# Tail-tile row layout without zero padding, et-pad memset moved to GpSimd, and a reordered step schedule

A Trainium2 kernel in raw Bass, reviewed for correctness before it was run.

## The reference

~~~python
import numpy as np
import jax
import jax.numpy as jnp
def _softmax(x, axis=-1):
    return jax.nn.softmax(x, axis=axis)
def _gelu(x):
    return jax.nn.gelu(x, approximate=True)
def _silu(x):
    return jax.nn.silu(x)
def _sigmoid(x):
    return jax.nn.sigmoid(x)
def _layernorm(x, axis=-1, eps=1e-05):
    m = jnp.mean(x, axis=axis, keepdims=True)
    v = jnp.var(x, axis=axis, keepdims=True)
    return (x - m) / jnp.sqrt(v + eps)
def _scatter_add(tgt, idx, src, axis=0):
    return tgt.at[idx].add(src)
def _segment_sum(src, seg, n):
    return jax.ops.segment_sum(src, seg, n)
kernel_name = 'mk_rec_standalone_d1_rec_r8_511c1a'
def setup_inputs(seed: int=0):
    np.random.seed(seed)
    _w = jnp.asarray
    def _rec_inputs():
        import jax
        import jax.numpy as jnp
        _rk = jax.random.key(seed)
        r_x_dense = -0.00338568 + 1.0005 * jax.random.normal(jax.random.fold_in(_rk, 1), (512, 13), jnp.float32)
        r_x_sparse = jnp.stack([jax.random.randint(jax.random.fold_in(jax.random.fold_in(_rk, 2), 0), (512,), 6, 49999, jnp.int32), jax.random.randint(jax.random.fold_in(jax.random.fold_in(_rk, 2), 1), (512,), 4, 49989, jnp.int32), jax.random.randint(jax.random.fold_in(jax.random.fold_in(_rk, 2), 2), (512,), 0, 49999, jnp.int32), jax.random.randint(jax.random.fold_in(jax.random.fold_in(_rk, 2), 3), (512,), 0, 49991, jnp.int32), jax.random.randint(jax.random.fold_in(jax.random.fold_in(_rk, 2), 4), (512,), 1, 49996, jnp.int32), jax.random.randint(jax.random.fold_in(jax.random.fold_in(_rk, 2), 5), (512,), 1, 6250, jnp.int32), jax.random.randint(jax.random.fold_in(jax.random.fold_in(_rk, 2), 6), (512,), 0, 49994, jnp.int32), jax.random.randint(jax.random.fold_in(jax.random.fold_in(_rk, 2), 7), (512,), 6, 49999, jnp.int32), jax.random.randint(jax.random.fold_in(jax.random.fold_in(_rk, 2), 8), (512,), 0, 6250, jnp.int32), jax.random.randint(jax.random.fold_in(jax.random.fold_in(_rk, 2), 9), (512,), 5, 49999, jnp.int32), jax.random.randint(jax.random.fold_in(jax.random.fold_in(_rk, 2), 10), (512,), 2, 49994, jnp.int32), jax.random.randint(jax.random.fold_in(jax.random.fold_in(_rk, 2), 11), (512,), 5, 49997, jnp.int32), jax.random.randint(jax.random.fold_in(jax.random.fold_in(_rk, 2), 12), (512,), 0, 49999, jnp.int32), jax.random.randint(jax.random.fold_in(jax.random.fold_in(_rk, 2), 13), (512,), 1, 49998, jnp.int32), jax.random.randint(jax.random.fold_in(jax.random.fold_in(_rk, 2), 14), (512,), 1, 49994, jnp.int32), jax.random.randint(jax.random.fold_in(jax.random.fold_in(_rk, 2), 15), (512,), 2, 6250, jnp.int32), jax.random.randint(jax.random.fold_in(jax.random.fold_in(_rk, 2), 16), (512,), 4, 49999, jnp.int32), jax.random.randint(jax.random.fold_in(jax.random.fold_in(_rk, 2), 17), (512,), 0, 6250, jnp.int32), jax.random.randint(jax.random.fold_in(jax.random.fold_in(_rk, 2), 18), (512,), 1, 49998, jnp.int32), jax.random.randint(jax.random.fold_in(jax.random.fold_in(_rk, 2), 19), (512,), 1, 49998, jnp.int32), jax.random.randint(jax.random.fold_in(jax.random.fold_in(_rk, 2), 20), (512,), 2, 49998, jnp.int32), jax.random.randint(jax.random.fold_in(jax.random.fold_in(_rk, 2), 21), (512,), 2, 49995, jnp.int32), jax.random.randint(jax.random.fold_in(jax.random.fold_in(_rk, 2), 22), (512,), 3, 49998, jnp.int32), jax.random.randint(jax.random.fold_in(jax.random.fold_in(_rk, 2), 23), (512,), 2, 49997, jnp.int32), jax.random.randint(jax.random.fold_in(jax.random.fold_in(_rk, 2), 24), (512,), 9, 6250, jnp.int32), jax.random.randint(jax.random.fold_in(jax.random.fold_in(_rk, 2), 25), (512,), 2, 49993, jnp.int32)], axis=1)
        return (r_x_dense, r_x_sparse)
    r_x_dense, r_x_sparse = _rec_inputs()
    def _L0_rec_setup():
        import jax, jax.numpy as jnp
        import numpy as np
        N_DENSE = 13
        N_FIELDS = 26
        VOCAB = 6250
        K = 64
        BATCH = 2048
        HID = N_FIELDS * (N_FIELDS - 1) // 2 + N_FIELDS * K + N_DENSE
        key = jax.random.key(seed)
        ks = jax.random.split(key, 7)
        x_dense = jax.random.normal(ks[0], (BATCH, N_DENSE), dtype=jnp.float32)
        x_sparse = jax.random.randint(ks[1], (BATCH, N_FIELDS), 0, VOCAB)
        lim_e = np.sqrt(6.0 / (VOCAB + K))
        emb_tables = jax.random.uniform(ks[2], (N_FIELDS, VOCAB, K), minval=-lim_e, maxval=lim_e, dtype=jnp.float32)
        lim1 = np.sqrt(1.0 / HID)
        w1 = jax.random.uniform(ks[3], (HID, HID), minval=-lim1, maxval=lim1, dtype=jnp.float32)
        b1 = jax.random.uniform(ks[4], (HID,), minval=-lim1, maxval=lim1, dtype=jnp.float32)
        w2 = jax.random.uniform(ks[5], (HID, 1), minval=-lim1, maxval=lim1, dtype=jnp.float32)
        b2 = jax.random.uniform(ks[6], (1,), minval=-lim1, maxval=lim1, dtype=jnp.float32)
        return {'x_dense': x_dense, 'x_sparse': x_sparse, 'emb_tables': emb_tables, 'w1': w1, 'b1': b1, 'w2': w2, 'b2': b2}
    _L0_rec_all = _L0_rec_setup()
    _L0_rec_in = {k: v for k, v in _L0_rec_all.items() if k in ('emb_tables', 'w1', 'b1', 'w2', 'b2')}
    del _L0_rec_all
    return {'r_x_dense': r_x_dense, 'r_x_sparse': r_x_sparse, 'L0_rec_emb_tables': _L0_rec_in['emb_tables'], 'L0_rec_w1': _L0_rec_in['w1'], 'L0_rec_b1': _L0_rec_in['b1'], 'L0_rec_w2': _L0_rec_in['w2'], 'L0_rec_b2': _L0_rec_in['b2']}
def reference(r_x_dense, r_x_sparse, L0_rec_emb_tables, L0_rec_w1, L0_rec_b1, L0_rec_w2, L0_rec_b2):
    import jax
    import jax.numpy as jnp
    def _L0_rec_ref(x_dense, x_sparse, emb_tables, w1, b1, w2, b2):
        import jax, jax.numpy as jnp
        import numpy as np
        N_DENSE = 13
        N_FIELDS = 26
        VOCAB = 6250
        K = 64
        BATCH = 2048
        HID = N_FIELDS * (N_FIELDS - 1) // 2 + N_FIELDS * K + N_DENSE
        B = x_dense.shape[0]
        field_idx = jnp.arange(N_FIELDS)
        sparse_embed = emb_tables[field_idx[None, :], x_sparse]
        z = sparse_embed.reshape(B, N_FIELDS * K)
        gram = jnp.einsum('bik,bjk->bij', sparse_embed, sparse_embed)
        iu, ju = jnp.triu_indices(N_FIELDS, k=1)
        inner = gram[:, iu, ju]
        dnn_in = jnp.concatenate([x_dense, z, inner], axis=-1)
        h = jax.nn.relu(dnn_in @ w1 + b1)
        out = jax.nn.sigmoid(h @ w2 + b2)
        return out
    y = _L0_rec_ref(r_x_dense, r_x_sparse, L0_rec_emb_tables, L0_rec_w1, L0_rec_b1, L0_rec_w2, L0_rec_b2)
    return y
_drawn_inputs = setup_inputs
def setup_inputs(seed=0):
    import zlib
    import numpy as np
    out = dict(_drawn_inputs(seed))
    spreads = {}
    factors = {'r_x_dense': 5.492,
     'L0_rec_emb_tables': 8.0,
     'L0_rec_w1': 6.258,
     'L0_rec_b1': 8.0,
     'L0_rec_w2': 7.857}
    for name, (base, spread) in spreads.items():
        noise = np.random.default_rng([zlib.crc32(name.encode()), seed]).standard_normal(out[name].shape)
        drawn = base * np.exp(spread * noise) if base else spread * noise
        out[name] = jnp.asarray(drawn.astype(out[name].dtype))
    for name, factor in factors.items():
        out[name] = (out[name] * factor).astype(out[name].dtype)
    return out
~~~

## The kernel before

This version passed the check below.

~~~python
from contextlib import ExitStack
import concourse.bass as bass
from concourse import mybir
ALU = mybir.AluOpType
ACT = mybir.ActivationFunctionType
AX = mybir.AxisListType
F32 = mybir.dt.float32
F32R = mybir.dt.float32r
I32 = mybir.dt.int32
U32 = mybir.dt.uint32
P = 128
BATCH, DENSE, FIELDS, VOCAB, K = 512, 13, 26, 6250, 64
PAIRS = FIELDS * (FIELDS - 1) // 2
HID = DENSE + FIELDS * K + PAIRS
BT = BATCH // P
ZT = FIELDS // 2
ROWS_G = FIELDS * FIELDS
HALF = FIELDS // 2
BLOCK_A = [9, 9, 7]
INNER = [n * HALF for n in BLOCK_A]
IT = len(BLOCK_A)
DENSE_AT = 96
NT = ZT + IT
KROWS = [P] * ZT + INNER[:-1] + [DENSE_AT + DENSE + 1]
CHUNKS = [[(0, 502), (502, 500)], [(1002, 500), (1502, 500)]]
HALF_AT = [0, 1002]
HALF_W = [1002, 1000]
HW = max(HALF_W)
RAW = 5
HL = 5
GROUPS = P // 4
PER_BANK = 4
ROUNDS = GROUPS // PER_BANK
AUX = 6
LEAD = 3
WARM = 16
FETCH = 7
PIECES = ([(0, t, h) for t in range(ZT) for h in (0, 1)]
          + [(0, t, h) for h in (1, 0) for t in range(ZT, NT)]
          + [(1, t, 1) for t in range(NT)] + [(2, t, 0) for t in range(NT)])
PIECE = {key: n for n, key in enumerate(PIECES)}
CELLS = {(0, 0): {0: 0, 1: 4}, (0, 1): {0: 2},
         (1, 1): {1: 0, 2: 4, 3: 2},
         (2, 0): {2: 0, 3: 4}}
RINGED = [n for n, (ph, t, h) in enumerate(PIECES) if t < ZT]
def products(ph, t):
    return [("product", PIECE[ph, t, h], bt) for h in ((0, 1) if ph == 0 else (2 - ph,)) for bt in CELLS[ph, h]]
def inner_products(ph, h, bt):
    return [("product", PIECE[ph, t, h], bt) for t in range(ZT, NT)]
def mixed(a, b):
    out = []
    for n in range(max(len(a), len(b))):
        out += a[n:n + 1] + b[n:n + 1]
    return out
def make_steps():
    def gram(bt):
        return [("gram", bt, rnd) for rnd in range(ROUNDS)]
    todo = [("transpose", 0, 0)]
    for t in range(ZT - 1):
        p = products(0, t)
        todo += p[:-1] + [("transpose", 0, t + 1)] + p[-1:]
    p = products(0, ZT - 1)
    todo += p[:1] + gram(0) + [("bounce", 0)] + p[1:] + gram(1)
    todo += [("bounce", 1), ("constants",), ("inner", 0)]
    todo += mixed(inner_products(0, 1, 0) + inner_products(0, 0, 0), [("transpose", 1, t) for t in range(4)])
    todo += [("inner", 1)] + mixed(inner_products(0, 0, 1), [("transpose", 1, t) for t in (4, 5)])
    for t in range(7):
        p = products(1, t)
        todo += p[:-1] + [("transpose", 1, t + 6)] + p[-1:]
    p = [s for t in range(7, ZT) for s in products(1, t)]
    todo += mixed(p[:8], gram(2)) + [("bounce", 2)] + mixed(p[8:16], gram(3)) + [("bounce", 3), ("inner", 2)] + p[16:]
    todo += inner_products(1, 1, 1) + inner_products(1, 1, 2) + [("inner", 3)] + inner_products(1, 1, 3)
    todo += [s for t in range(NT) for s in products(2, t)]
    steps, begun, split, loaded = [], 0, 0, 0
    left = [len(CELLS[ph, h]) for ph, t, h in PIECES]
    bounced = False
    for step in todo:
        if step[0] == "product":
            begun = max(begun, step[1])
        while True:
            if (split < min(begun + LEAD, len(PIECES) - 1) + 1 and (split < HL or left[split - HL] == 0)
                    and (bounced or split not in INNER_FIRST)
                    and (split not in RINGED or RINGED.index(split) < loaded)):
                steps.append(("split", split))
                split += 1
            elif (loaded < len(RINGED) and RINGED[loaded] <= begun + FETCH
                  and (loaded < RAW or RINGED[loaded - RAW] < split)):
                steps.append(("load", loaded))
                loaded += 1
            else:
                break
        steps.append(step)
        if step[0] == "product":
            left[step[1]] -= 1
        bounced = bounced or step[0] == "bounce"
    return steps
INNER_FIRST = [n for n, (ph, t, h) in enumerate(PIECES) if ph == 0 and t >= ZT]
STEPS = make_steps()
PRODUCTS = [s[1:] for s in STEPS if s[0] == "product"]
TRANSPOSES = [s[1:] for s in STEPS if s[0] == "transpose"]
SPLITS = [s for s in STEPS if s[0] in ("transpose", "inner")]
GRAMS = [s[1:] for s in STEPS if s[0] == "gram"]
AUX_USES = [[s for s in STEPS if s[0] in ("transpose", "gram") and s[2] % 2 == b] for b in range(2)]
COMPLETE = {}
for _k, (_n, _bt) in enumerate(PRODUCTS):
    if PIECES[_n][1] == NT - 1:
        COMPLETE[_k] = (PIECES[_n][0], CELLS[PIECES[_n][0], PIECES[_n][2]][_bt])
DRAINS = list(COMPLETE.values())
def split_count(bt, t):
    return SPLITS.index(("transpose", bt // 2, t) if t < ZT else ("inner", bt)) + 1
def transposed_count(pair, t):
    return TRANSPOSES.index((pair, t)) + 1
def gram_count(bt, rnd, b=None):
    through = GRAMS[:GRAMS.index((bt, rnd)) + 1]
    return len([g for g in through if b is None or g[1] % 2 == b])
def products_through(n):
    return max(k for k, p in enumerate(PRODUCTS) if p[0] == n) + 1
def build(nc, x_dense, x_sparse, emb, w1, b1, w2, b2, w_rows, out, gram_dram):
    with ExitStack() as ctx:
        def sb(name, shape, dt):
            return ctx.enter_context(nc.sbuf_tensor(name, shape, dt))
        def sem(name):
            return ctx.enter_context(nc.semaphore(name))
        x_idx = sb("x_idx", [P, BT, FIELDS], I32)
        field_base = sb("field_base", [P, BT, FIELDS], I32)
        wrap = sb("wrap", [P, BT, FIELDS], F32)
        wrapped = sb("wrapped", [P, BT, FIELDS], F32)
        clamped = sb("clamped", [P, BT, FIELDS], F32)
        row_idx = sb("row_idx", [P, BT, FIELDS], U32)
        w_row_idx = sb("w_row_idx", [P, IT], U32)
        dense = sb("dense", [P, BT, DENSE + 1], F32)
        ones = sb("ones", [P, P], F32)
        ident = sb("ident", [P, P], F32)
        E = sb("E", [P, ZT, 2, 2, K], F32)
        ET = sb("ET", [P, GROUPS, 4, 32], F32)
        G = sb("G", [P, FIELDS, P], F32)
        x_in = sb("x_in", [P, BT, IT, P], F32)
        x_hi = sb("x_hi", [P, NT, BATCH], F32R)
        x_lo = sb("x_lo", [P, NT, BATCH], F32R)
        w_raw = sb("w_raw", [P, RAW, HW], F32)
        w_in = sb("w_in", [P, IT, HID], F32)
        w_hi = sb("w_hi", [P, HL, HW], F32R)
        w_lo = sb("w_lo", [P, HL, HW], F32R)
        w2_all = sb("w2_all", [P, HID], F32)
        b2_all = sb("b2_all", [P, 1], F32)
        parts = sb("parts", [P, BT, 4], F32)
        logit = sb("logit", [P, BT], F32)
        result = sb("result", [P, BT], F32)
        bank = [ctx.enter_context(nc.psum_tensor(f"bank{n}", [P, 512], F32)) for n in range(8)]
        idx_landed = sem("idx_landed")
        base_ready = sem("base_ready")
        idx_step = sem("idx_step")
        idx_ready = sem("idx_ready")
        w_row_idx_landed = sem("w_row_idx_landed")
        bias_landed = sem("bias_landed")
        consts_landed = sem("consts_landed")
        dense_landed = sem("dense_landed")
        ones_ready = sem("ones_ready")
        ident_ready = sem("ident_ready")
        et_pad_ready = sem("et_pad_ready")
        x_in_zero = sem("x_in_zero")
        w_in_zero = sem("w_in_zero")
        dense_ones = sem("dense_ones")
        w_in_landed = sem("w_in_landed")
        e_landed = [sem(f"e_landed{t}") for t in range(ZT)]
        w_landed = [sem(f"w_landed{n}") for n in range(RAW)]
        dense_transposed = sem("dense_transposed")
        dense_copied = sem("dense_copied")
        e_transposed = sem("e_transposed")
        et0_ready = sem("et0_ready")
        et1_ready = sem("et1_ready")
        x_hi_ready = sem("x_hi_ready")
        x_split = sem("x_split")
        w_hi_ready = sem("w_hi_ready")
        w_split = sem("w_split")
        products_done = sem("products_done")
        drained = sem("drained")
        gram_done = sem("gram_done")
        g_copied = [sem(f"g_copied{b}") for b in range(2)]
        g_stored = sem("g_stored")
        x_in_landed = [sem(f"x_in_landed{bt}") for bt in range(BT)]
        logit_ready = sem("logit_ready")
        result_ready = sem("result_ready")
        out_stored = sem("out_stored")
        emb_rows = emb.rearrange("f v k -> (f v) k")
        z_rows = w1[DENSE:DENSE + FIELDS * K, :].rearrange("(t p) n -> t p n", p=P)
        def w_source(n):
            ph, t, h = PIECES[n]
            if t < ZT:
                return w_raw[0:P, RINGED.index(n) % RAW, 0:HALF_W[h]]
            return w_in[0:KROWS[t], t - ZT, HALF_AT[h]:HALF_AT[h] + HALF_W[h]]
        def w_parts(n):
            ph, t, h = PIECES[n]
            return (w_hi[0:KROWS[t], n % HL, 0:HALF_W[h]], w_lo[0:KROWS[t], n % HL, 0:HALF_W[h]])
        def x_parts(pair, t):
            b = slice(2 * pair * P, (2 * pair + 2) * P)
            return x_hi[:, t, b], x_lo[:, t, b]
        def x_inner_parts(bt):
            b = slice(bt * P, (bt + 1) * P)
            return x_hi[:, ZT:NT, b], x_lo[:, ZT:NT, b]
        def et_view(src, r, f):
            return src[64 * f:64 * f + 64, r * P:(r + 1) * P].rearrange("k (s g) -> k s g", s=4)
        def et_place(r, t, f):
            return ET[64 * r:64 * r + 64, :, :, 2 * t + f].rearrange("k g s -> k s g")
        def gram_view(src, s):
            v = src[32 * s:32 * s + FIELDS, 0:PER_BANK * 4 * FIELDS]
            return v.rearrange("i (g s j) -> i g s j", g=PER_BANK, s=4)[:, :, s, :]
        def gram_place(r, s, rnd):
            v = G[32 * r:32 * r + FIELDS, :, 32 * s + PER_BANK * rnd:32 * s + PER_BANK * (rnd + 1)]
            return v.rearrange("i j g -> i g j")
        block = ctx.enter_context(nc.Block())
        @block.sync
        def _(sp):
            sp.dma_start(x_idx[:], x_sparse.rearrange("(p t) f -> p t f", t=BT)).then_inc(idx_landed, 16)
            for step in STEPS:
                if step[0] == "load":
                    m = step[1]
                    ph, t, h = PIECES[RINGED[m]]
                    if m == 2:
                        sp.wait_ge(e_landed[0], 64)
                    if m >= RAW:
                        sp.wait_ge(w_split, RINGED[m - RAW] + 1)
                    sp.dma_start(w_source(RINGED[m]), z_rows[t, :, HALF_AT[h]:HALF_AT[h] + HALF_W[h]])\
                      .then_inc(w_landed[m % RAW], 16)
                    if m == RAW - 1:
                        sp.wait_ge(w_in_zero, 1)
                        sp.dma_start(w_in[DENSE_AT:DENSE_AT + DENSE, IT - 1, :], w1[0:DENSE, :])\
                          .then_inc(bias_landed, 16)
                        sp.dma_start(w_in[DENSE_AT + DENSE:DENSE_AT + DENSE + 1, IT - 1, :],
                                     b1.rearrange("(a n) -> a n", a=1)).then_inc(bias_landed, 16)
                if step[0] == "constants":
                    sp.dma_start(w2_all[:], w2.rearrange("n o -> (o n)").partition_broadcast(P))\
                      .then_inc(consts_landed, 16)
                    sp.dma_start(b2_all[:], b2.partition_broadcast(P)).then_inc(consts_landed, 16)
                if step[0] == "bounce":
                    bt = step[1]
                    r = bt % 2
                    for b in range(2):
                        sp.wait_ge(g_copied[b], gram_count(bt, ROUNDS - 1, b))
                    sp.dma_start(gram_dram[bt].rearrange("(i j) b -> i j b", i=FIELDS), G[32 * r:32 * r + FIELDS])\
                      .then_inc(g_stored, 16)
                    sp.wait_ge(g_stored, 16 * (bt + 1))
                    if bt == 0:
                        sp.wait_ge(x_in_zero, 2)
                    a0 = 0
                    for m, n in enumerate(BLOCK_A):
                        flat = gram_dram[bt, (FIELDS + 1) * a0:(FIELDS + 1) * (a0 + n), :]
                        sp.dma_start(x_in[0:INNER[m], bt, m, :],
                                     flat.rearrange("(a d) b -> a d b", a=n)[:, 1:1 + HALF, :])\
                          .then_inc(x_in_landed[bt], 16)
                        a0 += n
            sp.wait_ge(result_ready, 1)
            sp.dma_start(out.rearrange("(p t) o -> p (t o)", t=BT), result[:]).then_inc(out_stored, 16)
            sp.wait_ge(out_stored, 16)
        @block.gpsimd
        def _(pool):
            nc.gpsimd.iota(field_base[:], [[0, BT], [VOCAB, FIELDS]], base=0, channel_multiplier=0)\
              .then_inc(base_ready, 1)
            nc.gpsimd.memset(ones[:], 1.0).then_inc(ones_ready, 1)
            pool.wait_ge(ones_ready, 1)
            nc.gpsimd.affine_select(out=ident[:], in_=ones[:], compare_op=ALU.is_equal, fill=0.0, base=0,
                                    pattern=[[-1, P]], channel_multiplier=1).then_inc(ident_ready, 1)
            pool.wait_ge(idx_ready, 1)
            for pair in range(2):
                for t in range(ZT):
                    if pair == 1:
                        pool.wait_ge(e_transposed, transposed_count(0, t))
                    for r in range(2):
                        for f in range(2):
                            at = row_idx[:, 2 * pair + r, 2 * t + f:2 * t + f + 1]
                            nc.gpsimd.indirect_dma_start(
                                out=E[:, t, r, f, :], out_offset=None, in_=emb_rows,
                                in_offset=bass.IndirectOffsetOnAxis(ap=at, axis=0)).then_inc(e_landed[t], 16)
                if pair == 0:
                    pool.wait_ge(w_row_idx_landed, 16)
                    pool.wait_ge(w_in_zero, 1)
                    for m in range(IT):
                        nc.gpsimd.indirect_dma_start(
                            out=w_in[0:INNER[m], m, :], out_offset=None, in_=w1,
                            in_offset=bass.IndirectOffsetOnAxis(ap=w_row_idx[0:INNER[m], m:m + 1], axis=0))\
                          .then_inc(w_in_landed, 16)
        @block.scalar
        def _(act):
            act.dma_start(dense[:, :, 0:DENSE], x_dense.rearrange("(p t) d -> p t d", t=BT))\
               .then_inc(dense_landed, 16)
            act.dma_start(w_row_idx[:], w_rows).then_inc(w_row_idx_landed, 16)
            act.wait_ge(dense_transposed, 1)
            act.wait_ge(x_in_zero, 1)
            nc.scalar.copy(x_in[DENSE_AT:DENSE_AT + DENSE + 1, :, IT - 1, :],
                           bank[AUX][0:DENSE + 1, :].rearrange("p (a b) -> p a b", a=BT)).then_inc(dense_copied, 1)
            for step in STEPS:
                if step[0] == "split":
                    n = step[1]
                    if PIECES[n][1] < ZT:
                        m = RINGED.index(n)
                        act.wait_ge(w_landed[m % RAW], 16 * (m // RAW + 1))
                    else:
                        act.wait_ge(w_in_landed, 16 * IT)
                        act.wait_ge(bias_landed, 32)
                    if n >= HL:
                        act.wait_ge(products_done, products_through(n - HL))
                    nc.scalar.copy(w_parts(n)[0], w_source(n)).then_inc(w_hi_ready, 1)
                if step[0] == "transpose":
                    pair, t = step[1:]
                    src = bank[AUX + t % 2]
                    act.wait_ge(e_transposed, transposed_count(pair, t))
                    nc.scalar.copy(x_parts(pair, t)[0], src[:, 0:2 * P]).then_inc(x_hi_ready, 1)
                    if pair == 1:
                        act.wait_ge(gram_done, gram_count(1, ROUNDS - 1))
                    for f in range(2):
                        last = nc.scalar.copy(et_place(0, t, f), et_view(src, 0, f))
                    last.then_inc(et0_ready, 1)
                if step[0] == "gram" and step[2] % 2 == 0:
                    bt, rnd = step[1:]
                    act.wait_ge(gram_done, gram_count(bt, rnd))
                    if bt >= 2:
                        act.wait_ge(g_stored, 16 * (bt - 1))
                    for s in range(4):
                        last = nc.scalar.copy(gram_place(bt % 2, s, rnd), gram_view(bank[AUX + rnd % 2], s))
                    last.then_inc(g_copied[rnd % 2], 1)
                if step[0] == "inner":
                    bt = step[1]
                    act.wait_ge(x_in_landed[bt], 16 * IT)
                    act.wait_ge(x_in_zero, 2)
                    if bt == 0:
                        act.wait_ge(dense_copied, 1)
                    nc.scalar.copy(x_inner_parts(bt)[0], x_in[:, bt, :, :]).then_inc(x_hi_ready, 1)
            act.wait_ge(logit_ready, 1)
            act.wait_ge(consts_landed, 32)
            nc.scalar.activation(result[:], logit[:], ACT.Sigmoid, bias=b2_all[:, 0:1]).then_inc(result_ready, 1)
        @block.vector
        def _(dve):
            nc.vector.memset(dense[:, :, DENSE:DENSE + 1], 1.0).then_inc(dense_ones, 1)
            dve.wait_ge(idx_landed, 16)
            nc.vector.tensor_scalar(wrap[:], x_idx[:], 0.0, float(VOCAB), ALU.is_lt, ALU.mult).then_inc(idx_step, 1)
            dve.wait_ge(idx_step, 1)
            nc.vector.tensor_tensor(wrapped[:], x_idx[:], wrap[:], ALU.add).then_inc(idx_step, 1)
            dve.wait_ge(idx_step, 2)
            nc.vector.tensor_scalar(clamped[:], wrapped[:], 0.0, float(VOCAB - 1), ALU.max, ALU.min)\
              .then_inc(idx_step, 1)
            dve.wait_ge(idx_step, 3)
            dve.wait_ge(base_ready, 1)
            nc.vector.tensor_tensor(row_idx[:], clamped[:], field_base[:], ALU.add).then_inc(idx_ready, 1)
            nc.vector.memset(x_in[64:P, :, IT - 1, :], 0.0).then_inc(x_in_zero, 1)
            nc.vector.memset(x_in[96:P, :, 0:IT - 1, :], 0.0).then_inc(x_in_zero, 1)
            nc.vector.memset(w_in[64:P, IT - 1, :], 0.0).then_inc(w_in_zero, 1)
            nc.vector.memset(ET[:, :, :, FIELDS:32], 0.0).then_inc(et_pad_ready, 1)
            for step in STEPS:
                if step[0] == "split":
                    n = step[1]
                    dve.wait_ge(w_hi_ready, n + 1)
                    hi, lo = w_parts(n)
                    nc.vector.tensor_tensor(lo, w_source(n), hi.bitcast(F32), ALU.subtract).then_inc(w_split, 1)
                if step[0] == "transpose":
                    pair, t = step[1:]
                    dve.wait_ge(x_hi_ready, SPLITS.index(step) + 1)
                    dve.wait_ge(et0_ready, transposed_count(pair, t))
                    hi, lo = x_parts(pair, t)
                    nc.vector.tensor_tensor(lo, bank[AUX + t % 2][:, 0:2 * P], hi.bitcast(F32), ALU.subtract)\
                      .then_inc(x_split, 1)
                    if pair == 1:
                        dve.wait_ge(gram_done, gram_count(1, ROUNDS - 1))
                    for f in range(2):
                        last = nc.vector.tensor_copy(et_place(1, t, f), et_view(bank[AUX + t % 2], 1, f))
                    last.then_inc(et1_ready, 1)
                if step[0] == "gram" and step[2] % 2 == 1:
                    bt, rnd = step[1:]
                    dve.wait_ge(gram_done, gram_count(bt, rnd))
                    if bt >= 2:
                        dve.wait_ge(g_stored, 16 * (bt - 1))
                    for s in range(4):
                        last = nc.vector.tensor_copy(gram_place(bt % 2, s, rnd), gram_view(bank[AUX + rnd % 2], s))
                    last.then_inc(g_copied[rnd % 2], 1)
                if step[0] == "inner":
                    bt = step[1]
                    dve.wait_ge(x_hi_ready, SPLITS.index(step) + 1)
                    hi, lo = x_inner_parts(bt)
                    nc.vector.tensor_tensor(lo, x_in[:, bt, :, :], hi.bitcast(F32), ALU.subtract)\
                      .then_inc(x_split, 1)
                if step[0] == "product" and PIECES[step[1]][1] == NT - 1:
                    n, bt = step[1:]
                    ph, t, h = PIECES[n]
                    if (ph, CELLS[ph, h][bt]) == DRAINS[0]:
                        dve.wait_ge(consts_landed, 32)
                    dve.wait_ge(products_done, PRODUCTS.index((n, bt)) + 1)
                    for q, (at, width) in enumerate(CHUNKS[h]):
                        cell = bank[CELLS[ph, h][bt] + q][:, 0:width]
                        nc.vector.scalar_tensor_tensor(
                            out=cell, in0=cell, scalar=0.0, in1=w2_all[:, at:at + width], op0=ALU.max,
                            op1=ALU.mult, accum_out=parts[:, bt, 2 * h + q:2 * h + q + 1]).then_inc(drained, 1)
            dve.wait_ge(drained, 2 * len(DRAINS))
            nc.vector.tensor_reduce(logit[:], parts[:], AX.X, ALU.add).then_inc(logit_ready, 1)
        @block.tensor
        def _(pe):
            pe.wait_ge(ident_ready, 1)
            pe.wait_ge(dense_landed, 16)
            pe.wait_ge(dense_ones, 1)
            for bt in range(BT):
                last = nc.tensor.transpose(bank[AUX][0:DENSE + 1, bt * P:(bt + 1) * P], dense[:, bt, :], ident[:])
            last.then_inc(dense_transposed, 1)
            for n in range(WARM):
                nc.tensor.matmul(bank[0][:, 0:P], ident[:], ones[:], start=True, stop=True)
            def wait_aux(step):
                uses = AUX_USES[step[2] % 2]
                n = uses.index(step)
                if n == 0:
                    if step[2] % 2 == 0:
                        pe.wait_ge(dense_copied, 1)
                elif uses[n - 1][0] == "transpose":
                    pe.wait_ge(et1_ready, transposed_count(*uses[n - 1][1:]))
                else:
                    pe.wait_ge(g_copied[step[2] % 2], gram_count(*uses[n - 1][1:], b=step[2] % 2))
            for step in STEPS:
                if step[0] == "transpose":
                    pair, t = step[1:]
                    pe.wait_ge(e_landed[t], 64 * (pair + 1))
                    wait_aux(step)
                    for r in range(2):
                        last = nc.tensor.transpose(bank[AUX + t % 2][:, r * P:(r + 1) * P],
                                                   E[:, t, r, :, :].rearrange("p f k -> p (f k)"), ident[:])
                    last.then_inc(e_transposed, 1)
                if step[0] == "gram":
                    bt, rnd = step[1:]
                    r = bt % 2
                    wait_aux(step)
                    if rnd == 0:
                        pe.wait_ge((et0_ready, et1_ready)[r], ZT * (bt // 2 + 1))
                        if bt == 0:
                            pe.wait_ge(et_pad_ready, 1)
                    for q in range(PER_BANK):
                        e = ET[64 * r:64 * r + 64, PER_BANK * rnd + q]
                        last = nc.tensor.matmul(
                            bank[AUX + rnd % 2][:, q * 4 * FIELDS:(q + 1) * 4 * FIELDS],
                            e.rearrange("k s f -> k (s f)"), e[:, :, 0:FIELDS], start=True, stop=True)
                    last.then_inc(gram_done, 1)
                if step[0] == "product":
                    n, bt = step[1:]
                    ph, t, h = PIECES[n]
                    b0 = CELLS[ph, h][bt]
                    pe.wait_ge(w_split, n + 1)
                    pe.wait_ge(x_split, split_count(bt, t))
                    if t == 0 and ph > 0:
                        pe.wait_ge(drained, 2 * (DRAINS.index((ph - 1, b0)) + 1))
                    hi, lo = w_parts(n)
                    xh = x_hi[0:KROWS[t], t, bt * P:(bt + 1) * P]
                    xl = x_lo[0:KROWS[t], t, bt * P:(bt + 1) * P]
                    for m, (x, w) in enumerate(((xh, hi), (xh, lo), (xl, hi))):
                        for q, (at, width) in enumerate(CHUNKS[h]):
                            cols = slice(at - HALF_AT[h], at - HALF_AT[h] + width)
                            last = nc.tensor.matmul(bank[b0 + q][:, 0:width], x, w[:, cols],
                                                    start=(t == 0 and m == 0), stop=(t == NT - 1 and m == 2))
                    last.then_inc(products_done, 1)
def kernel(r_x_dense, r_x_sparse, L0_rec_emb_tables, L0_rec_w1, L0_rec_b1, L0_rec_w2, L0_rec_b2):
    import numpy as np
    import concourse.bacc as bacc
    from concourse.bass_utils import run_bass_kernel_spmd
    triu = {}
    for i in range(FIELDS):
        for j in range(i + 1, FIELDS):
            triu[i, j] = DENSE + FIELDS * K + len(triu)
    w_rows = np.zeros((P, IT), np.uint32)
    a0 = 0
    for m, n in enumerate(BLOCK_A):
        for a in range(n):
            for d in range(HALF):
                i, j = divmod((FIELDS + 1) * (a0 + a) + d + 1, FIELDS)
                w_rows[a * HALF + d, m] = triu[min(i, j), max(i, j)]
        a0 += n
    arrays = {
        "x_dense": np.ascontiguousarray(r_x_dense), "x_sparse": np.ascontiguousarray(r_x_sparse),
        "emb": np.ascontiguousarray(L0_rec_emb_tables), "w1": np.ascontiguousarray(L0_rec_w1),
        "b1": np.ascontiguousarray(L0_rec_b1), "w2": np.ascontiguousarray(L0_rec_w2),
        "b2": np.ascontiguousarray(L0_rec_b2), "w_rows": w_rows,
    }
    nc = bacc.Bacc("TRN2", target_bir_lowering=False, num_devices=1)
    args = [nc.dram_tensor(name, a.shape, mybir.dt.from_np(a.dtype), kind="ExternalInput").ap()
            for name, a in arrays.items()]
    out = nc.dram_tensor("out", (BATCH, 1), F32, kind="ExternalOutput").ap()
    gram_dram = nc.dram_tensor("gram_dram", (BT, ROWS_G, P), F32, kind="Internal").ap()
    build(nc, *args, out, gram_dram)
    return run_bass_kernel_spmd(nc, [arrays], core_ids=[0]).results[0]["out"]
~~~

## The change

The last contraction tile is repacked as 13 dense rows, 91 inner-product rows and one ones/bias row. The zero fills of `x_in` and `w_in` then go away, and one indirect gather fetches the dense weight rows together with the pair rows. The inner-tile splits touch only the rows that the matmuls read. The `ET` pad memset moves to GpSimd, only two splits come before the first transpose, and the gram rounds and bounces move so that their latency hides behind products.

~~~diff
--- before.py
+++ after.py
@@ -18,11 +18,12 @@
 HALF = FIELDS // 2
 BLOCK_A = [9, 9, 7]
 INNER = [n * HALF for n in BLOCK_A]
 IT = len(BLOCK_A)
-DENSE_AT = 96
 NT = ZT + IT
-KROWS = [P] * ZT + INNER[:-1] + [DENSE_AT + DENSE + 1]
+INNER_AT = [0, 0, DENSE]
+ONES_AT = DENSE + INNER[-1]
+KROWS = [P] * ZT + INNER[:-1] + [ONES_AT + 1]
 CHUNKS = [[(0, 502), (502, 500)], [(1002, 500), (1502, 500)]]
 HALF_AT = [0, 1002]
 HALF_W = [1002, 1000]
 HW = max(HALF_W)
@@ -59,20 +60,24 @@
     for t in range(ZT - 1):
         p = products(0, t)
         todo += p[:-1] + [("transpose", 0, t + 1)] + p[-1:]
     p = products(0, ZT - 1)
-    todo += p[:1] + gram(0) + [("bounce", 0)] + p[1:] + gram(1)
-    todo += [("bounce", 1), ("constants",), ("inner", 0)]
+    todo += gram(0) + [("bounce", 0)] + p[:1] + gram(1) + [("bounce", 1), ("constants",)] + p[1:] + [("inner", 0)]
     todo += mixed(inner_products(0, 1, 0) + inner_products(0, 0, 0), [("transpose", 1, t) for t in range(4)])
     todo += [("inner", 1)] + mixed(inner_products(0, 0, 1), [("transpose", 1, t) for t in (4, 5)])
     for t in range(7):
         p = products(1, t)
         todo += p[:-1] + [("transpose", 1, t + 6)] + p[-1:]
     p = [s for t in range(7, ZT) for s in products(1, t)]
-    todo += mixed(p[:8], gram(2)) + [("bounce", 2)] + mixed(p[8:16], gram(3)) + [("bounce", 3), ("inner", 2)] + p[16:]
+    for bt in (2, 3):
+        g = gram(bt)
+        for n in range(0, ROUNDS, 2):
+            todo += [p.pop(0)] + g[n:n + 2]
+        todo += [("bounce", bt)]
+    todo += p[:4] + [("inner", 2)] + p[4:]
     todo += inner_products(1, 1, 1) + inner_products(1, 1, 2) + [("inner", 3)] + inner_products(1, 1, 3)
     todo += [s for t in range(NT) for s in products(2, t)]
-    steps, begun, split, loaded = [], 0, 0, 0
+    steps, begun, split, loaded = [], 1 - LEAD, 0, 0
     left = [len(CELLS[ph, h]) for ph, t, h in PIECES]
     bounced = False
     for step in todo:
         if step[0] == "product":
@@ -127,9 +132,9 @@
         wrapped = sb("wrapped", [P, BT, FIELDS], F32)
         clamped = sb("clamped", [P, BT, FIELDS], F32)
         row_idx = sb("row_idx", [P, BT, FIELDS], U32)
         w_row_idx = sb("w_row_idx", [P, IT], U32)
-        dense = sb("dense", [P, BT, DENSE + 1], F32)
+        dense = sb("dense", [P, BT, DENSE], F32)
         ones = sb("ones", [P, P], F32)
         ident = sb("ident", [P, P], F32)
         E = sb("E", [P, ZT, 2, 2, K], F32)
         ET = sb("ET", [P, GROUPS, 4, 32], F32)
@@ -157,11 +162,9 @@
         dense_landed = sem("dense_landed")
         ones_ready = sem("ones_ready")
         ident_ready = sem("ident_ready")
         et_pad_ready = sem("et_pad_ready")
-        x_in_zero = sem("x_in_zero")
-        w_in_zero = sem("w_in_zero")
-        dense_ones = sem("dense_ones")
+        ones_row_ready = sem("ones_row_ready")
         w_in_landed = sem("w_in_landed")
         e_landed = [sem(f"e_landed{t}") for t in range(ZT)]
         w_landed = [sem(f"w_landed{n}") for n in range(RAW)]
         dense_transposed = sem("dense_transposed")
@@ -194,11 +197,12 @@
             return (w_hi[0:KROWS[t], n % HL, 0:HALF_W[h]], w_lo[0:KROWS[t], n % HL, 0:HALF_W[h]])
         def x_parts(pair, t):
             b = slice(2 * pair * P, (2 * pair + 2) * P)
             return x_hi[:, t, b], x_lo[:, t, b]
-        def x_inner_parts(bt):
+        INNER_PARTS = [(KROWS[ZT], slice(0, IT - 1)), (KROWS[NT - 1], slice(IT - 1, IT))]
+        def x_inner_parts(bt, rows, tiles):
             b = slice(bt * P, (bt + 1) * P)
-            return x_hi[:, ZT:NT, b], x_lo[:, ZT:NT, b]
+            return [x[0:rows, ZT + tiles.start:ZT + tiles.stop, b] for x in (x_hi, x_lo)]
         def et_view(src, r, f):
             return src[64 * f:64 * f + 64, r * P:(r + 1) * P].rearrange("k (s g) -> k s g", s=4)
         def et_place(r, t, f):
             return ET[64 * r:64 * r + 64, :, :, 2 * t + f].rearrange("k g s -> k s g")
@@ -215,20 +219,17 @@
             for step in STEPS:
                 if step[0] == "load":
                     m = step[1]
                     ph, t, h = PIECES[RINGED[m]]
-                    if m == 2:
+                    if m == 4:
                         sp.wait_ge(e_landed[0], 64)
                     if m >= RAW:
                         sp.wait_ge(w_split, RINGED[m - RAW] + 1)
                     sp.dma_start(w_source(RINGED[m]), z_rows[t, :, HALF_AT[h]:HALF_AT[h] + HALF_W[h]])\
                       .then_inc(w_landed[m % RAW], 16)
                     if m == RAW - 1:
-                        sp.wait_ge(w_in_zero, 1)
-                        sp.dma_start(w_in[DENSE_AT:DENSE_AT + DENSE, IT - 1, :], w1[0:DENSE, :])\
+                        sp.dma_start(w_in[ONES_AT:ONES_AT + 1, IT - 1, :], b1.rearrange("(a n) -> a n", a=1))\
                           .then_inc(bias_landed, 16)
-                        sp.dma_start(w_in[DENSE_AT + DENSE:DENSE_AT + DENSE + 1, IT - 1, :],
-                                     b1.rearrange("(a n) -> a n", a=1)).then_inc(bias_landed, 16)
                 if step[0] == "constants":
                     sp.dma_start(w2_all[:], w2.rearrange("n o -> (o n)").partition_broadcast(P))\
                       .then_inc(consts_landed, 16)
                     sp.dma_start(b2_all[:], b2.partition_broadcast(P)).then_inc(consts_landed, 16)
@@ -240,13 +241,13 @@
                     sp.dma_start(gram_dram[bt].rearrange("(i j) b -> i j b", i=FIELDS), G[32 * r:32 * r + FIELDS])\
                       .then_inc(g_stored, 16)
                     sp.wait_ge(g_stored, 16 * (bt + 1))
                     if bt == 0:
-                        sp.wait_ge(x_in_zero, 2)
+                        sp.wait_ge(ones_row_ready, 1)
                     a0 = 0
                     for m, n in enumerate(BLOCK_A):
                         flat = gram_dram[bt, (FIELDS + 1) * a0:(FIELDS + 1) * (a0 + n), :]
-                        sp.dma_start(x_in[0:INNER[m], bt, m, :],
+                        sp.dma_start(x_in[INNER_AT[m]:INNER_AT[m] + INNER[m], bt, m, :],
                                      flat.rearrange("(a d) b -> a d b", a=n)[:, 1:1 + HALF, :])\
                           .then_inc(x_in_landed[bt], 16)
                         a0 += n
             sp.wait_ge(result_ready, 1)
@@ -256,8 +257,9 @@
         def _(pool):
             nc.gpsimd.iota(field_base[:], [[0, BT], [VOCAB, FIELDS]], base=0, channel_multiplier=0)\
               .then_inc(base_ready, 1)
             nc.gpsimd.memset(ones[:], 1.0).then_inc(ones_ready, 1)
+            nc.gpsimd.memset(ET[:, :, :, FIELDS:32], 0.0).then_inc(et_pad_ready, 1)
             pool.wait_ge(ones_ready, 1)
             nc.gpsimd.affine_select(out=ident[:], in_=ones[:], compare_op=ALU.is_equal, fill=0.0, base=0,
                                     pattern=[[-1, P]], channel_multiplier=1).then_inc(ident_ready, 1)
             pool.wait_ge(idx_ready, 1)
@@ -272,32 +274,31 @@
                                 out=E[:, t, r, f, :], out_offset=None, in_=emb_rows,
                                 in_offset=bass.IndirectOffsetOnAxis(ap=at, axis=0)).then_inc(e_landed[t], 16)
                 if pair == 0:
                     pool.wait_ge(w_row_idx_landed, 16)
-                    pool.wait_ge(w_in_zero, 1)
                     for m in range(IT):
+                        n = INNER_AT[m] + INNER[m]
                         nc.gpsimd.indirect_dma_start(
-                            out=w_in[0:INNER[m], m, :], out_offset=None, in_=w1,
-                            in_offset=bass.IndirectOffsetOnAxis(ap=w_row_idx[0:INNER[m], m:m + 1], axis=0))\
+                            out=w_in[0:n, m, :], out_offset=None, in_=w1,
+                            in_offset=bass.IndirectOffsetOnAxis(ap=w_row_idx[0:n, m:m + 1], axis=0))\
                           .then_inc(w_in_landed, 16)
         @block.scalar
         def _(act):
-            act.dma_start(dense[:, :, 0:DENSE], x_dense.rearrange("(p t) d -> p t d", t=BT))\
+            act.dma_start(dense[:], x_dense.rearrange("(p t) d -> p t d", t=BT))\
                .then_inc(dense_landed, 16)
             act.dma_start(w_row_idx[:], w_rows).then_inc(w_row_idx_landed, 16)
             act.wait_ge(dense_transposed, 1)
-            act.wait_ge(x_in_zero, 1)
-            nc.scalar.copy(x_in[DENSE_AT:DENSE_AT + DENSE + 1, :, IT - 1, :],
-                           bank[AUX][0:DENSE + 1, :].rearrange("p (a b) -> p a b", a=BT)).then_inc(dense_copied, 1)
+            nc.scalar.copy(x_in[0:DENSE, :, IT - 1, :],
+                           bank[AUX][0:DENSE, :].rearrange("p (a b) -> p a b", a=BT)).then_inc(dense_copied, 1)
             for step in STEPS:
                 if step[0] == "split":
                     n = step[1]
                     if PIECES[n][1] < ZT:
                         m = RINGED.index(n)
                         act.wait_ge(w_landed[m % RAW], 16 * (m // RAW + 1))
                     else:
                         act.wait_ge(w_in_landed, 16 * IT)
-                        act.wait_ge(bias_landed, 32)
+                        act.wait_ge(bias_landed, 16)
                     if n >= HL:
                         act.wait_ge(products_done, products_through(n - HL))
                     nc.scalar.copy(w_parts(n)[0], w_source(n)).then_inc(w_hi_ready, 1)
                 if step[0] == "transpose":
@@ -320,18 +321,19 @@
                     last.then_inc(g_copied[rnd % 2], 1)
                 if step[0] == "inner":
                     bt = step[1]
                     act.wait_ge(x_in_landed[bt], 16 * IT)
-                    act.wait_ge(x_in_zero, 2)
                     if bt == 0:
                         act.wait_ge(dense_copied, 1)
-                    nc.scalar.copy(x_inner_parts(bt)[0], x_in[:, bt, :, :]).then_inc(x_hi_ready, 1)
+                        act.wait_ge(ones_row_ready, 1)
+                    for rows, tiles in INNER_PARTS:
+                        last = nc.scalar.copy(x_inner_parts(bt, rows, tiles)[0], x_in[0:rows, bt, tiles, :])
+                    last.then_inc(x_hi_ready, 1)
             act.wait_ge(logit_ready, 1)
             act.wait_ge(consts_landed, 32)
             nc.scalar.activation(result[:], logit[:], ACT.Sigmoid, bias=b2_all[:, 0:1]).then_inc(result_ready, 1)
         @block.vector
         def _(dve):
-            nc.vector.memset(dense[:, :, DENSE:DENSE + 1], 1.0).then_inc(dense_ones, 1)
             dve.wait_ge(idx_landed, 16)
             nc.vector.tensor_scalar(wrap[:], x_idx[:], 0.0, float(VOCAB), ALU.is_lt, ALU.mult).then_inc(idx_step, 1)
             dve.wait_ge(idx_step, 1)
             nc.vector.tensor_tensor(wrapped[:], x_idx[:], wrap[:], ALU.add).then_inc(idx_step, 1)
@@ -340,12 +342,9 @@
               .then_inc(idx_step, 1)
             dve.wait_ge(idx_step, 3)
             dve.wait_ge(base_ready, 1)
             nc.vector.tensor_tensor(row_idx[:], clamped[:], field_base[:], ALU.add).then_inc(idx_ready, 1)
-            nc.vector.memset(x_in[64:P, :, IT - 1, :], 0.0).then_inc(x_in_zero, 1)
-            nc.vector.memset(x_in[96:P, :, 0:IT - 1, :], 0.0).then_inc(x_in_zero, 1)
-            nc.vector.memset(w_in[64:P, IT - 1, :], 0.0).then_inc(w_in_zero, 1)
-            nc.vector.memset(ET[:, :, :, FIELDS:32], 0.0).then_inc(et_pad_ready, 1)
+            nc.vector.memset(x_in[96:ONES_AT + 1, :, IT - 1, :], 1.0).then_inc(ones_row_ready, 1)
             for step in STEPS:
                 if step[0] == "split":
                     n = step[1]
                     dve.wait_ge(w_hi_ready, n + 1)
@@ -373,11 +372,12 @@
                     last.then_inc(g_copied[rnd % 2], 1)
                 if step[0] == "inner":
                     bt = step[1]
                     dve.wait_ge(x_hi_ready, SPLITS.index(step) + 1)
-                    hi, lo = x_inner_parts(bt)
-                    nc.vector.tensor_tensor(lo, x_in[:, bt, :, :], hi.bitcast(F32), ALU.subtract)\
-                      .then_inc(x_split, 1)
+                    for rows, tiles in INNER_PARTS:
+                        hi, lo = x_inner_parts(bt, rows, tiles)
+                        last = nc.vector.tensor_tensor(lo, x_in[0:rows, bt, tiles, :], hi.bitcast(F32), ALU.subtract)
+                    last.then_inc(x_split, 1)
                 if step[0] == "product" and PIECES[step[1]][1] == NT - 1:
                     n, bt = step[1:]
                     ph, t, h = PIECES[n]
                     if (ph, CELLS[ph, h][bt]) == DRAINS[0]:
@@ -393,11 +393,10 @@
         @block.tensor
         def _(pe):
             pe.wait_ge(ident_ready, 1)
             pe.wait_ge(dense_landed, 16)
-            pe.wait_ge(dense_ones, 1)
             for bt in range(BT):
-                last = nc.tensor.transpose(bank[AUX][0:DENSE + 1, bt * P:(bt + 1) * P], dense[:, bt, :], ident[:])
+                last = nc.tensor.transpose(bank[AUX][0:DENSE, bt * P:(bt + 1) * P], dense[:, bt, :], ident[:])
             last.then_inc(dense_transposed, 1)
             for n in range(WARM):
                 nc.tensor.matmul(bank[0][:, 0:P], ident[:], ones[:], start=True, stop=True)
             def wait_aux(step):
@@ -458,14 +457,15 @@
     for i in range(FIELDS):
         for j in range(i + 1, FIELDS):
             triu[i, j] = DENSE + FIELDS * K + len(triu)
     w_rows = np.zeros((P, IT), np.uint32)
+    w_rows[0:DENSE, IT - 1] = np.arange(DENSE)
     a0 = 0
     for m, n in enumerate(BLOCK_A):
         for a in range(n):
             for d in range(HALF):
                 i, j = divmod((FIELDS + 1) * (a0 + a) + d + 1, FIELDS)
-                w_rows[a * HALF + d, m] = triu[min(i, j), max(i, j)]
+                w_rows[INNER_AT[m] + a * HALF + d, m] = triu[min(i, j), max(i, j)]
         a0 += n
     arrays = {
         "x_dense": np.ascontiguousarray(r_x_dense), "x_sparse": np.ascontiguousarray(r_x_sparse),
         "emb": np.ascontiguousarray(L0_rec_emb_tables), "w1": np.ascontiguousarray(L0_rec_w1),
~~~

## The check

The check is the build for the chip, then a run in the instruction-level simulator with its race detector on. The run must end, and the outputs must be finite and agree with the reference within bounds. The ways it can end:

A. it passes
B. a data race: two accesses to the same memory (SBUF, PSUM or DRAM) that nothing orders, a PSUM bank conflict among them
C. a semaphore race: a wait that different increments can meet, or an increment or clear that is not ordered with a wait and can change what the wait sees
D. deadlock or hang: instructions wait on each other for ever, whether the build finds the cycle, the simulator stops, or the run times out
E. NaN or inf turns up in an output or on the way
F. wrong values: finite, but they differ from the reference by more than the check allows
G. a read of memory that was never written or still holds another tile's data, or an access out of bounds
H. the build refuses the kernel: no space, an operand or instruction that the hardware rules do not allow, or a check of the builder such as low-precision accumulation
I. the chip stops the program with an error

## The review, before the run

**Tail tile rows.** `INNER_AT = [0, 0, 13]`, `ONES_AT = 104` and `KROWS[13:] = [117, 117, 105]`.
- `x_in[..., 2, :]`: ACT copies dense into rows 0–12. The bounce DMAs write rows 13–103. The DVE memset `x_in[96:ONES_AT + 1, :, IT - 1, :]` sets rows 96–104 to 1.0.
- The memset overlaps the DMA on rows 96–103. SP runs `sp.wait_ge(ones_row_ready, 1)` at bounce 0 before any `x_in` DMA, and later bounces follow in SP order. Row 104 keeps the ones.
- The dense copy (0–12) is disjoint from both other writers, so dropping its wait is safe.
- `w_in[..., 2, :]`: the gather covers rows 0–103 and the bias DMA covers row 104. They are disjoint, and no memset is left to order against.
- `w_rows[0:13, 2]` is 0..12 and the pair rows start at 13, which matches `x_in` row for row.

**Uninitialised reads.** The split reads `x_in[0:117, bt, 0:2]` and `x_in[0:105, bt, 2:3]`, all written. `w_source` reads 117, 117 and 105 rows, all written. Products read `x_hi`/`x_lo` on `0:KROWS[t]`, exactly the rows split. `dense` is now filled whole by its DMA, and ACT reads only `bank[AUX][0:13]`, which the four transposes fill.

**Counts.**
- `bias_landed` gets one DMA, and the wait is 16.
- `w_in_landed` gets three, and the wait is 48.
- The inner step issues two copies, but only `last` increments `x_hi_ready`, so there is one count per `SPLITS` entry. `x_split` works the same way. Incrementing on the last of several in-order instructions is the pattern `et0_ready` already used.
- ACT waits on `x_in_landed[bt]`, `dense_copied` and `ones_row_ready`. DVE inherits all three through `x_hi_ready`.

**ET pad on GpSimd.** The memset touches columns 26–31, and every `et_place` writes columns 0–25. PE waits on `et_pad_ready` before the first gram. In the earlier version the DVE pad memset was likewise unordered with ACT's first `et_place`, so element-disjoint writes are not new.

**Schedule.** This deserves the least trust. Every engine walks one `STEPS` list, so the deadlock to look for in the new order is a wait on a later step.
- Start: `begun = -2` gives a split limit of 2 and loads with index ≤ 5. The list opens load 0, split 0, load 1, split 1, loads 2–5, transpose (0,0). Load 5 waits for `w_split` ≥ 1, and split 0 precedes it. Load 4 waits for `e_landed[0]` ≥ 64, which depends only on the index work ahead of the loop.
- `gram(0)` now precedes piece 24. Transpose (0,12) sits before the last product of t=11, so `et0_ready` ≥ 13 is reachable.
- After bounce 0, splits 26 and 27 come before product (24, 0). Pieces 21 and 22 are already finished. The splits wait on the `w_in` gathers, which depend on no step.
- Split 29 needs piece 24 finished, and (24, 1) comes before it. Split 34 waits for (29, 1), and product 34 is much later.
- In phase 1, `p` has 18 products. Eight are popped among grams 2 and 3, four precede `inner 2`, and six follow. Products for bt 2 and bt 3 on the inner tiles come after `inner 2` and `inner 3`.

**PSUM.** `AUX_USES`, `gram_count` and `DRAINS` are derived from the new order. Gram (2,0) reuses bank 6 after transpose (1,12), and `wait_aux` waits on `et1_ready`. Overwriting `ET` for pair 1 still waits for `gram_done` ≥ 16. Overwriting `G` for bt 2 and 3 waits on `g_stored`.

**Rings.** `w_raw`, `w_hi` and `w_lo` reuse keeps its `w_split` and `products_done` waits.

**Build rules.** Compute operands start at partitions 0 or 96. The DMAs at partitions 13 and 104 are free of that rule. `dense` shrinks, so SBUF use does not grow. The 13-column fp32 transpose is an odd width, but the Trainium skill's PSUM page states its pairing rule only for 1- and 2-byte transposes.

**Numerics.** Same three-product split and same fp32 accumulation order over tiles; only zero rows go away.

Chances: A 91, B 3, C 1, D 1.5, E 0.5, F 1, G 0.5, H 1.2, I 0.3.

Forecast: A

## The result

The version passed the check.

## Why

The run passed, so the accesses it exercised were ordered and the values agreed within bounds. The accounts below come from the code. No version with a line left out was run.

**Ones row against the bounce.** `nc.vector.memset(x_in[96:ONES_AT + 1, :, IT - 1, :], 1.0)` covers partitions 96 to 104, because the memset starts at 96 while only row 104 is wanted. The third bounce DMA writes rows 13 to 103, so rows 96 to 103 have two writers. `sp.wait_ge(ones_row_ready, 1)` at bounce 0 puts the memset first, and later bounces follow on the same engine. If nothing put the memset first, the two writes would race, and a late memset would put 1.0 over pair products (not run).

**Row mapping.** Activations and weights must use the same rows. `x_in` takes dense at 0–12, pairs at `INNER_AT[m]:INNER_AT[m] + INNER[m]` (13–103) and ones at 104. `w_in` takes indices from `w_rows[0:DENSE, IT - 1] = np.arange(DENSE)` and `w_rows[INNER_AT[m] + a * HALF + d, m]`, and `b1` lands at `ONES_AT`. Had `INNER_AT[m]` been left out of the `w_rows` line, the pair weights would start at row 0, giving finite but wrong sums (not run).

**Dropped zero fills.** Rows 105–127 of the last tile and 117–127 of the other two are now never written. `INNER_PARTS` reads 117 rows of tiles 0 and 1 and 105 rows of tile 2. `w_source` and the matmuls use `KROWS`, which holds the same numbers. One copy of 117 rows over all three tiles would have read unwritten `x_in` rows 105–116 of the last tile, which the simulator fills with NaN (not run).

**Counts.** `bias_landed` has one DMA and a wait of 16; three gathers match `16 * IT` = 48. Each inner step makes two copies and two subtractions, but only `last` increments. `split_count` still counts one per `SPLITS` entry. An increment on both instructions would have let later waits pass early (not run).

**ET pad.** The pad memset writes columns 26–31 and the placements write 0–25. PE waits on `et_pad_ready` before the first gram. The memset also precedes the `affine_select` that raises `ident_ready` on the same engine, and PE waits on `ident_ready` before any transpose.

**Schedule.** `begun = 1 - LEAD` = -2 gives a split limit of 2. The list opens with load 0, split 0, load 1, split 1 and loads 2 to 5. Load 5 waits for `w_split` 1, and split 0 stands before it. Load 4 waits for `e_landed[0]` 64, whose gathers wait on no step of the list. After bounce 0, splits 26 and 27 need pieces 21 and 22 finished, which they are. They also wait on the `w_in` gathers, which wait on no step. Split 34 needs (29, 1), which comes before product 34. Had a split been listed before the product that frees its slot, ACT would wait for a later step (not run).

**Unsettled.** The pass does not show how close the values are to the bounds. It also does not show whether the new order is faster.

## On a chip

The inner step now signals two instructions (copies on ACT, subtractions on DVE) through an increment on the second alone; the simulator accepts this, and the Trainium skill's TensorE page calls these queues strict FIFO, but nothing shown measures that the first instruction's last writes have landed when the second signals. The same pattern already stood in the earlier version for `et0_ready`. No chip run is shown.

## The review in hindsight

The forecast was right. What decided it was the rewritten tail tile. The review laid out each writer's rows, found the overlap on rows 96–103, and closed it with `sp.wait_ge(ones_row_ready, 1)`. It then matched the 117, 117 and 105 rows written against those read. Counting out the opening of `STEPS` and the splits around bounce 0 tested the deadlock question with numbers at those places.

Four statements are looser than the code.
- "Every engine walks one `STEPS` list" leaves out GpSimd, which runs its own gather loop and waits on `e_transposed` for the second pair.
- The `ET` passage argues from the old version that unordered, disjoint writes are "not new". For DVE the pair is new, since its own memset used to come earlier on the same engine. In the new version there is also a chain: the memset precedes the `affine_select` behind `ident_ready`, and PE waits on that before any transpose.
- "Compute operands start at partitions 0 or 96" holds for the operands the change adds or alters, but not for all of them. `et_place` starts at 64 when its `r` is 1, and `gram_place` at 32.
- "only zero rows go away" leaves out that the dense and pair rows of the last tile also move to other partitions, so the place of each term within that tile's sum changes.

None of these affects the result.

## What to carry to other kernels

When a zero fill is removed, list for each tile the rows written and the rows read by every copy, split and matmul, and require every row read to be among the rows written. When a fill must start at a lower partition than wanted, find the wait that puts it before the writer of the extra rows. When rows move, move the indices of both operands by the same offset. When a generated schedule changes, expand its opening and the places where steps were moved, and check that no wait points at a later step.
